# A change to a kernel

A Trainium2 kernel in raw Bass. Each change is traced through the code before it is run; then its result is given, and at the end why.

## The inputs

From the reference program:

~~~python
kernel_name = 'mk_cond_resid_d2_seqx_r2_80887e'
_drawn_inputs = setup_inputs
def setup_inputs(seed: int=0):
    np.random.seed(seed)
    _w = jnp.asarray
    def _rec_inputs():
        import jax
        import jax.numpy as jnp
        _rk = jax.random.key(seed)
        x = 0.5 + 0.2887 * jax.random.normal(jax.random.fold_in(_rk, 1), (2, 2048, 512), jnp.float32)
        _lenS = 2048 - jax.random.randint(jax.random.fold_in(_rk, 7), (2,), 0, max(1, 2048 // 4) + 1, jnp.int32)
        _lenS2 = 2048 - jax.random.randint(jax.random.fold_in(_rk, 8), (2,), 0, max(1, 2048 // 4) + 1, jnp.int32)
        condB_zX = jax.random.uniform(jax.random.fold_in(_rk, 11), (2,), jnp.float32, 0.0, 0.983423)
        condB_zY = jax.random.uniform(jax.random.fold_in(_rk, 12), (2,), jnp.float32, 0.0, 0.979075)
        condB_zR = jax.random.uniform(jax.random.fold_in(_rk, 13), (2,), jnp.float32, 0.0, 0.9968)
        itok_B_0_2 = jax.random.randint(jax.random.fold_in(_rk, 14), (2,), 0, 3, jnp.int32)
        return (x, condB_zX, condB_zY, condB_zR, itok_B_0_2)
    x, condB_zX, condB_zY, condB_zR, itok_B_0_2 = _rec_inputs()
    def _L0_cond_setup():
        import jax, jax.numpy as jnp
        import numpy as np
        key = jax.random.key(seed)
        k1, k2, k3, k4 = jax.random.split(key, 4)
        B, H, W = (64, 512, 512)
        return {'y': jax.random.uniform(k1, (B, H, W), dtype=jnp.float32), 'zX': jax.random.uniform(k2, (B, 1), dtype=jnp.float32), 'zY': jax.random.uniform(k3, (B, 1), dtype=jnp.float32), 'zR': jax.random.uniform(k4, (B, 1), dtype=jnp.float32), 'dx': 1, 'dy': 1}
    _L0_cond_all = _L0_cond_setup()
    _L0_cond_in = {k: v for k, v in _L0_cond_all.items() if k in ()}
    del _L0_cond_all
    def _L1_cond_setup():
        import jax, jax.numpy as jnp
        import numpy as np
        NEG_INF = -1e+30
        key = jax.random.key(seed)
        k1, k2, k3, k4, k5 = jax.random.split(key, 5)
        B, S, D, A = (16, 512, 512, 128)
        hidden = jax.random.normal(k1, (B, S, D), dtype=jnp.float32)
        W1 = jax.random.normal(k2, (D, A), dtype=jnp.float32) / np.sqrt(D)
        b1 = jax.random.normal(k3, (A,), dtype=jnp.float32) * 0.01
        v = jax.random.normal(k4, (A,), dtype=jnp.float32) / np.sqrt(A)
        prompt_type_ids = jax.random.randint(k5, (B,), 0, 3, dtype=jnp.int32)
        return {'hidden': hidden, 'W1': W1, 'b1': b1, 'v': v, 'prompt_type_ids': prompt_type_ids}
    _L1_cond_all = _L1_cond_setup()
    _L1_cond_in = {k: v for k, v in _L1_cond_all.items() if k in ('W1', 'b1', 'v')}
    del _L1_cond_all
    return {'x': x, 'condB_zX': condB_zX, 'condB_zY': condB_zY, 'condB_zR': condB_zR, 'itok_B_0_2': itok_B_0_2, 'L1_cond_W1': _L1_cond_in['W1'], 'L1_cond_b1': _L1_cond_in['b1'], 'L1_cond_v': _L1_cond_in['v']}
def setup_inputs(seed=0):
    import zlib
    import numpy as np
    out = dict(_drawn_inputs(seed))
    spreads = {}
    factors = {}
    for name, (base, spread) in spreads.items():
        noise = np.random.default_rng([zlib.crc32(name.encode()), seed]).standard_normal(out[name].shape)
        drawn = base * np.exp(spread * noise) if base else spread * noise
        out[name] = jnp.asarray(drawn.astype(out[name].dtype))
    for name, factor in factors.items():
        out[name] = (out[name] * factor).astype(out[name].dtype)
    return out
~~~

## The kernel

This version passes the check below. Lines that stand in the diff are not repeated here, as marked.

~~~python
from contextlib import ExitStack
import concourse.bass as bass
from concourse import mybir
NB = 2
S = 2048
D = 512
A = 128
P = 128
GB = 4
T = GB * P
NBLK = S // P
NG = S // T
TOT = NB * NBLK
GROUPS = NB * NG
DC = D // P
# ... lines 16 to 24 stand in the diff
def build(nc, x, zX, zY, zR, itok, W1, b1, v, out):
    f32, i32 = mybir.dt.float32, mybir.dt.int32
    ALU, ACT = mybir.AluOpType, mybir.ActivationFunctionType
    ctx = ExitStack()
    with ctx:
        def sb(name, shape, dt=f32):
            return ctx.enter_context(nc.sbuf_tensor(name, shape, dt))
        def pb(name):
# ... lines 33 to 39 stand in the diff
        x1T = sb("x1T", [P, RS, DC, T])
        G = sb("G", [P, RS, DC, T])
        hT = sb("hT", [A, T])
        srow = sb("srow", [P, S])
        pos = sb("pos", [P, S])
        outs = sb("outs", [P, OS, D])
        ident = sb("ident", [P, P])
        tri = sb("tri", [P, NB, P])
        bT = sb("bT", [P, DC, 2 * TOT])
        W1s = sb("W1s", [P, DC, A])
        b1s = sb("b1s", [A, 1])
        vs = sb("vs", [A, 1])
        vrep = sb("vrep", [A, P])
        z = sb("z", [P, 3, NB])
        ti = sb("ti", [P, NB], i32)
        tf = sb("tf", [P, NB])
        t = sb("t", [P, 3, NB])
        allow = sb("allow", [P, 3, NB])
        pen = sb("pen", [P, 3, NB])
        cslope = sb("cslope", [P, NB])
        cbase = sb("cbase", [P, NB])
        nzR = sb("nzR", [P, NB])
        cdia = sb("cdia", [P, NB])
        L_r = sb("L_r", [P, T + 1])
        ab = sb("ab", [P, 2, T])
        one = sb("one", [P, 1])
        cnt = sb("cnt", [P, NBLK])
        cnti = sb("cnti", [P, NBLK], i32)
        fac = sb("fac", [P, TOT])
        pooled = sb("pooled", [P, 2, D])
        vabs = sb("vabs", [A, 1])
        fast = sb("fast", [P, NB])
        fasti = sb("fasti", [P, NB], i32)
        mF = sb("mF", [P, S + 1])
        mB = sb("mB", [P, S + 1])
        LF = sb("LF", [P, S + 1])
        LB = sb("LB", [P, S + 1])
        w3 = sb("w3", [P, 3, T])
        rden = sb("rden", [P, T])
        dec = sb("dec", [P, T])
        brow = dec[0:2 * TOT, :]
        wgt = sb("wgt", [P, T])
        offd = wgt[:, 0:P]
        back = L_r
        carry = sb("carry", [P, DC])
# ... lines 85 to 96 stand in the diff
        s_tri = sem("s_tri"); s_bt = sem("s_bt"); s_vrep = sem("s_vrep"); s_bT = sem("s_bT")
        s_xs = sem("s_xs"); s_pad = sem("s_pad"); s_lr = sem("s_lr"); s_sq = sem("s_sq"); s_loc = sem("s_loc")
        s_A = sem("s_A"); s_xT = sem("s_xT"); s_fix = sem("s_fix")
        s_h = sem("s_h"); s_hT = sem("s_hT"); s_s = sem("s_s"); s_srow = sem("s_srow")
        s_G = sem("s_G"); s_bk = sem("s_bk"); s_o = sem("s_o")
        s_store = [sem(f"s_store{k}") for k in range(OS)]
        s_dve = sem("s_dve")
        s_dp = [sem(f"s_dp{n}") for n in range(NB)]
        s_dg = [sem(f"s_dg{n}") for n in range(NB)]
        s_arg = [sem(f"s_arg{n}") for n in range(NB)]
        s_exp = [sem(f"s_exp{n}") for n in range(NB)]
        s_garg = [sem(f"s_garg{n}") for n in range(NB)]
        s_gexp = [sem(f"s_gexp{n}") for n in range(NB)]
# ... lines 110 to 142 stand in the diff
            act.dma_start(b1s[:, :], b1.rearrange("(p a) -> p a", a=1)).then_inc(s_w, 16)
            act.dma_start(vs[:, :], v.rearrange("(p a) -> p a", a=1)).then_inc(s_w, 16)
            for n in range(NB):
                base = 2 * NBLK * n
                act.dma_start(brow[base:base + 1, :], x[n, 1:2, :]).then_inc(s_brow, 16)
                act.dma_start(brow[base + 1:base + NBLK, :], x[n, P - 1:S - 1:P, :]).then_inc(s_brow, 16)
                act.dma_start(brow[base + NBLK:base + 2 * NBLK - 1, :], x[n, P:S:P, :]).then_inc(s_brow, 16)
# ... lines 150 to 157 stand in the diff
                    act.wait_ge(s_loc, p - 1)
                nc.scalar.activation(xs[:, p % 2, :, 1:D + 1], src, ACT.Copy, scale=z[:, 0, p // (NBLK // 2):p // (NBLK // 2) + 1]).then_inc(s_xs, 1)
                nc.scalar.activation(sq[:, p % 2, :, :], src, ACT.Square).then_inc(s_sq, 1)
            def keep_x1T(i):
                k, b = divmod(i, GB)
                act.wait_ge(s_A, i + 1)
                if k >= RS:
                    act.wait_ge(s_bk, GB * (k - RS + 1))
                nc.scalar.activation(x1T[:, k % RS, :, b * P:(b + 1) * P],
                                     xps[i % XP][:, :].rearrange("p (c t) -> p c t", c=DC), ACT.Copy).then_inc(s_xT, 1)
            def tanh(k):
                act.wait_ge(s_h, k + 1)
                if k >= 1:
                    act.wait_ge(s_s, k)
                if k == 0:
                    act.wait_ge(s_w, 48)
                nc.scalar.activation(hT[:, :], hps[:, :], ACT.Tanh, bias=b1s[:, 0:1]).then_inc(s_hT, 1)
# ... lines 175 to 182 stand in the diff
                    return
                step = [0]
                def exp(tile):
                    step[0] += 1
                    act.wait_ge(s_garg[n], step[0])
                    nc.scalar.activation(tile, tile, ACT.Exp).then_inc(s_gexp[n], 1)
                with act.If(short[n] == 0):
                    for _ in range(NG):
                        exp(ab[:, :, :])
                    for _ in range(NG):
                        exp(ab[:, :, :])
                        exp(w3[:, :, :])
                with act.Else():
                    act.nop()
            def exp_prefix(k):
# ... lines 198 to 204 stand in the diff
                act.wait_ge(s_bkQ, j + 1)
                if j % GB == 0:
                    act.wait_ge(s_fac, j // GB + 1)
                if j >= 2:
                    act.wait_ge(s_o, j - 1)
# ... lines 210 to 246 stand in the diff
            seq = [0]
            def link(ins):
                seq[0] += 1
                ins.then_inc(s_pool, 1)
                pool.wait_ge(s_pool, seq[0])
            def reflect(p):
                pool.wait_ge(s_xs, p + 1)
                w = xs[:, p % 2]
                pool.tensor_copy(w[:, :, 0:1], w[:, :, 2:3]).then_inc(s_pad, 1)
                pool.tensor_copy(w[:, :, D + 1:D + 2], w[:, :, D - 1:D]).then_inc(s_pad, 1)
            link(pool.memset(ident[:, :], 0.0))
            link(pool.affine_select(out=ident[:, :], in_=ident[:, :], compare_op=ALU.not_equal, fill=1.0, base=0,
                                    pattern=[[-1, P]], channel_multiplier=1))
            link(pool.memset(offd, 0.0))
            for side in (1, -1):
                link(pool.affine_select(out=offd, in_=offd, compare_op=ALU.not_equal, fill=1.0, base=side,
                                        pattern=[[-1, P]], channel_multiplier=1))
            pool.nop().then_inc(s_con, 1)
            reflect(0)
            reflect(1)
            pool.memset(one[:, :], 1.0).then_inc(s_cnt, 1)
            link(pool.iota(cnti[:, :], pattern=[[P, NBLK]], base=1, channel_multiplier=1))
            pool.tensor_copy(cnt[:, :], cnti[:, :]).then_inc(s_cnt, 1)
            posi = pos[:, :].bitcast(i32)
            link(pool.iota(posi, pattern=[[1, S]], base=1, channel_multiplier=0))
            pool.tensor_copy(pos[:, :], posi).then_inc(s_pos, 1)
            for p in range(2, TOT // 2):
                reflect(p)
        @block.vector
        def _(dve):
            vec = nc.vector
            def chain(s):
                seq = [0]
                def link(ins):
                    seq[0] += 1
                    ins.then_inc(s, 1)
                    dve.wait_ge(s, seq[0])
                return link
            link = chain(s_dve)
            plink = [chain(s) for s in s_dp]
            glink = [chain(s) for s in s_dg]
            dve.wait_ge(s_small, 64)
            link(vec.tensor_tensor(cdia[:, :], z[:, 0, :], z[:, 1, :], ALU.add))
            link(vec.scalar_tensor_tensor(out=cdia[:, :], in0=cdia[:, :], scalar=-2.0, in1=z[:, 2, :], op0=ALU.mult, op1=ALU.add))
            link(vec.tensor_scalar(cdia[:, :], cdia[:, :], 1.0, None, ALU.add))
            link(vec.tensor_scalar(nzR[:, :], z[:, 2, :], -1.0, None, ALU.mult))
            dve.wait_ge(s_con, 1)
            for n in range(NB):
                link(vec.tensor_scalar(tri[:, n, :], ident[:, :], cdia[:, n:n + 1], None, ALU.mult))
                vec.scalar_tensor_tensor(out=tri[:, n, :], in0=offd, scalar=z[:, 1, n:n + 1], in1=tri[:, n, :],
                                         op0=ALU.mult, op1=ALU.add).then_inc(s_tri, 1)
            dve.wait_ge(s_tri, NB)
            def local(p):
                n = p // (NBLK // 2)
                dve.wait_ge(s_pad, 2 * (p + 1))
                if p >= 2:
                    dve.wait_ge(s_A, 2 * (p - 1))
                w = xs[:, p % 2]
                vec.tensor_tensor(loc[:, p % 2, :, :], w[:, :, 0:D], w[:, :, 2:D + 2], ALU.add).then_inc(s_lr, 1)
                dve.wait_ge(s_lr, p + 1)
                dve.wait_ge(s_sq, p + 1)
                vec.scalar_tensor_tensor(out=loc[:, p % 2, :, :], in0=sq[:, p % 2, :, :], scalar=nzR[:, n:n + 1],
                                         in1=loc[:, p % 2, :, :], op0=ALU.mult, op1=ALU.add).then_inc(s_loc, 1)
            def borders(k):
                n, g = divmod(k, NG)
                dve.wait_ge(s_xT, GB * (k + 1))
                if k == 0:
                    dve.wait_ge(s_bT, NB)
                w = x1T[:, k % RS, :, :].rearrange("p c (b t) -> p c b t", b=GB)
                for side, col in ((0, 0), (NBLK, P - 1)):
                    at = 2 * NBLK * n + side + GB * g
                    edge = w[:, :, :, col:col + 1].rearrange("p c b t -> p c (b t)")
                    vec.tensor_tensor(edge, edge, bT[:, :, at:at + GB], ALU.add).then_inc(s_fix, 1)
            def constants():
                dve.wait_ge(s_w, 48)
                vec.tensor_scalar(vrep[:, :], ident[:, :], 0.0, vs[:, 0:1], ALU.mult, ALU.add).then_inc(s_vrep, 1)
                vec.scalar_tensor_tensor(out=vabs[:, :], in0=vs[:, :], scalar=-1.0, in1=vs[:, :], op0=ALU.mult, op1=ALU.max).then_inc(s_vrep, 1)
                dve.wait_ge(s_bt, 1)
                border = lps[:, 0:DC * 2 * TOT].rearrange("p (c r) -> p c r", c=DC)
# ... lines 326 to 331 stand in the diff
                link(vec.tensor_tensor(t[:, 2, :], t[:, 0, :], t[:, 1, :], ALU.add))
                link(vec.tensor_scalar(t[:, 2, :], t[:, 2, :], -1.0, 1.0, ALU.mult, ALU.add))
                for k, flag in enumerate((1, 0, 2)):
                    link(vec.tensor_scalar(allow[:, k, :], t[:, flag, :], -1.0, 1.0, ALU.mult, ALU.add))
                link(vec.tensor_scalar(pen[:, :, :], allow[:, :, :], BIG, -BIG, ALU.mult, ALU.add))
                link(vec.tensor_tensor(cslope[:, :], t[:, 0, :], t[:, 1, :], ALU.subtract))
                link(vec.tensor_scalar(cbase[:, :], t[:, 1, :], float(S + 1), None, ALU.mult))
                link(vec.scalar_tensor_tensor(out=cbase[:, :], in0=t[:, 2, :], scalar=float(S - 1), in1=cbase[:, :],
                                              op0=ALU.mult, op1=ALU.add))
                dve.wait_ge(s_v1, 1)
                link(vec.tensor_scalar(fast[:, :], t[:, 0, :], 0.0, None, ALU.mult))
                link(vec.tensor_scalar(fast[:, :], fast[:, :], lps[:, 511:512], V_MAX, ALU.add, ALU.is_le))
                link(vec.tensor_tensor(fast[:, :], fast[:, :], t[:, 0, :], ALU.mult))
                vec.tensor_copy(fasti[:, :], fast[:, :]).then_inc(s_fast, 1)
                dve.wait_ge(s_fast, 1)
            def slot_free(k):
                if k >= RS:
                    dve.wait_ge(s_bk, GB * (k - RS + 1))
            def over_chunks(row):
                return row.rearrange("p (o t) -> p o t", o=1).to_broadcast([P, DC, T])
            def prefix_rho(k):
                n, g = divmod(k, NG)
# ... lines 354 to 364 stand in the diff
                dve.wait_ge(s_exp[n], g + 1)
                if k >= 1:
                    dve.wait_ge(s_Lc, k)
                if g == 0:
                    dve.wait_ge(s_cnt, 2)
# ... lines 370 to 388 stand in the diff
                f = fac[:, GB * k:GB * (k + 1)]
                dve.wait_ge(s_Lc, k + 1)
                lk(vec.tensor_tensor(f, lps[:, 0:GB], cnt[:, GB * g:GB * (g + 1)], ALU.mult))
                vec.reciprocal(f, f).then_inc(s_fac, 1)
                dve.wait_ge(s_fac, k + 1)
            def general(k):
                n = k // NG
                lk = glink[n]
                step = [0]
                def exp(ins):
                    step[0] += 1
                    ins.then_inc(s_garg[n], 1)
                    dve.wait_ge(s_gexp[n], step[0])
                dve.wait_ge(s_srow, k + 1)
                dve.wait_ge(s_pos, 1)
                dve.wait_ge(s_fix, 2 * (k + 1))
                dve.wait_ge(s_Lc, k)
                slot_free(k)
                for col, val in ((mF[:, 0:1], -BIG), (mB[:, S:S + 1], -BIG), (LF[:, 0:1], 0.0), (LB[:, S:S + 1], 0.0)):
                    lk(vec.memset(col, val))
                lk(vec.tensor_tensor_scan(mF[:, 1:S + 1], srow[:, :], srow[:, :], mF[:, 0:1], ALU.max, ALU.max))
                lk(vec.tensor_tensor_scan(mB[:, 0:S][:, ::-1], srow[:, ::-1], srow[:, ::-1], mB[:, S:S + 1], ALU.max, ALU.max))
                for g in range(NG):
                    o, slot = g * T, (NG * n + g) % RS
                    lk(vec.tensor_tensor(ab[:, 0, :], mF[:, o:o + T], mF[:, o + 1:o + T + 1], ALU.subtract))
                    exp(vec.tensor_tensor(ab[:, 1, :], srow[:, o:o + T], mF[:, o + 1:o + T + 1], ALU.subtract))
                    lk(vec.tensor_tensor_scan(LF[:, o + 1:o + T + 1], ab[:, 0, :], ab[:, 1, :], LF[:, o:o + 1], ALU.mult, ALU.add))
                    lk(vec.tensor_tensor(G[:, slot, :, :], x1T[:, slot, :, :], over_chunks(ab[:, 1, :]), ALU.mult))
                    for c in range(DC):
                        row = G[:, slot, c, :]
                        start = 0.0 if g == 0 else G[:, (NG * n + g - 1) % RS, c, T - 1:T]
                        lk(vec.tensor_tensor_scan(row, ab[:, 0, :], row, start, ALU.mult, ALU.add))
                for g in reversed(range(NG)):
                    o, slot = g * T, (NG * n + g) % RS
                    lk(vec.tensor_tensor(ab[:, 0, :], mB[:, o + 1:o + T + 1], mB[:, o:o + T], ALU.subtract))
                    exp(vec.tensor_tensor(ab[:, 1, :], srow[:, o:o + T], mB[:, o:o + T], ALU.subtract))
                    lk(vec.tensor_tensor_scan(LB[:, o:o + T][:, ::-1], ab[:, 0, ::-1], ab[:, 1, ::-1], LB[:, o + T:o + T + 1],
                                              ALU.mult, ALU.add))
                    src = (mF[:, o:o + T], mB[:, o + 1:o + T + 1], srow[:, o:o + T])
                    lk(vec.tensor_scalar(rden[:, :], src[0], pen[:, 0, n:n + 1], None, ALU.add))
                    for q in (1, 2):
                        lk(vec.scalar_tensor_tensor(out=rden[:, :], in0=src[q], scalar=pen[:, q, n:n + 1], in1=rden[:, :],
                                                    op0=ALU.add, op1=ALU.max))
                    for q in range(3):
                        lk(vec.tensor_tensor(w3[:, q, :], src[q], rden[:, :], ALU.subtract))
                    exp(vec.tensor_scalar(w3[:, :, :], w3[:, :, :], CLAMP, None, ALU.min))
                    for q in range(3):
                        lk(vec.tensor_scalar(w3[:, q, :], w3[:, q, :], allow[:, q, n:n + 1], None, ALU.mult))
                    lk(vec.tensor_tensor(dec[:, :], w3[:, 0, :], LF[:, o:o + T], ALU.mult))
                    lk(vec.tensor_tensor(wgt[:, :], w3[:, 1, :], LB[:, o + 1:o + T + 1], ALU.mult))
                    lk(vec.tensor_tensor(dec[:, :], dec[:, :], wgt[:, :], ALU.add))
                    lk(vec.tensor_tensor(dec[:, :], dec[:, :], w3[:, 2, :], ALU.add))
                    lk(vec.tensor_scalar(wgt[:, :], pos[:, o:o + T], cslope[:, n:n + 1], cbase[:, n:n + 1], ALU.mult, ALU.add))
                    lk(vec.tensor_tensor(dec[:, :], dec[:, :], wgt[:, :], ALU.mult))
                    lk(vec.reciprocal(rden[:, :], dec[:, :]))
                    for q in range(3):
                        lk(vec.tensor_tensor(w3[:, q, :], w3[:, q, :], rden[:, :], ALU.mult))
                    for c in range(DC):
                        row, x1row = G[:, slot, c, :], x1T[:, slot, c, :]
                        if g == NG - 1:
                            lk(vec.memset(back[:, T:T + 1], 0.0))
                        else:
                            lk(vec.tensor_copy(back[:, T:T + 1], carry[:, c:c + 1]))
                        lk(vec.tensor_tensor(back[:, 0:T], x1row, ab[:, 1, :], ALU.mult))
                        lk(vec.tensor_tensor_scan(back[:, 0:T][:, ::-1], ab[:, 0, ::-1], back[:, 0:T][:, ::-1], back[:, T:T + 1],
                                                  ALU.mult, ALU.add))
                        lk(vec.tensor_copy(carry[:, c:c + 1], back[:, 0:1]))
                        lk(vec.tensor_tensor(wgt[:, 1:T], w3[:, 0, 1:T], row[:, 0:T - 1], ALU.mult))
                        if g == 0:
                            lk(vec.memset(wgt[:, 0:1], 0.0))
                        else:
                            before = G[:, (NG * n + g - 1) % RS, c, T - 1:T]
                            lk(vec.tensor_tensor(wgt[:, 0:1], w3[:, 0, 0:1], before, ALU.mult))
                        lk(vec.tensor_tensor(dec[:, :], w3[:, 1, :], back[:, 1:T + 1], ALU.mult))
# ... lines 463 to 470 stand in the diff
                with dve.Else():
                    other(k)
            def nothing(k):
                dve.nop()
            def no_L(k):
                if k >= 1:
                    dve.wait_ge(s_Lc, k)
                vec.memset(L_r[0:1, :], 1.0).then_inc(s_L, 1)
                dve.wait_ge(s_L, k + 1)
            def scan_general(k):
                if k % NG == NG - 1:
                    general(k)
                else:
                    dve.nop()
            def one_factor(k):
                dve.wait_ge(s_Lc, k + 1)
                vec.memset(fac[:, GB * k:GB * (k + 1)], 1.0).then_inc(s_fac, 1)
            def output(j):
                dve.wait_ge(s_pl, j + 1)
                dve.wait_ge(s_bk, j + 1)
                if j >= OS:
                    dve.wait_ge(s_store[j % OS], 16 * (j // OS))
                vec.tensor_tensor(outs[:, j % OS, :], pooled[:, j % 2, :], bps[(2 * j + 1) % BP][:, :], ALU.add).then_inc(s_o, 1)
# ... lines 494 to 533 stand in the diff
                x_there(pe, p)
                pe.wait_ge(s_loc, p + 1)
                if i >= XP:
# ... lines 537 to 549 stand in the diff
                    last = mm(hps[:, :], W1s[:, c, :], x1T[:, k % RS, c, :], start=(c == 0), stop=(c == DC - 1))
# ... lines 551 to 559 stand in the diff
                    pe.wait_ge(s_fac, k)
                else:
                    pe.wait_ge(s_fast, 1)
                for b in range(GB):
                    last = nc.tensor.transpose(lps[:, b:b + 1], L_r[0:1, 1 + b * P:1 + (b + 1) * P], ident[0:1, 0:1])
                last.then_inc(s_Lc, 1)
            def bank_free(f):
                if f >= BP:
                    j, of_x1 = divmod(f - BP, 2)
# ... lines 569 to 575 stand in the diff
                    for c in range(DC):
                        last = nc.tensor.transpose(ps[:, c * P:(c + 1) * P], src[:, k % RS, c, b * P:(b + 1) * P], ident[:, :])
# ... lines 578 to 620 stand in the diff
    import numpy as np
    import concourse.bacc as bacc
    from concourse.bass_utils import run_bass_kernel_spmd
    nc = bacc.Bacc("TRN2", target_bir_lowering=False, num_devices=1)
    arrays, args = {}, []
    for name in _INS:
        a = np.ascontiguousarray(inputs[name])
        arrays[f"in_{name}"] = a
        args.append(nc.dram_tensor(f"in_{name}", a.shape, mybir.dt.from_np(a.dtype), kind="ExternalInput").ap())
    out = nc.dram_tensor("out", (NB, S, D), mybir.dt.float32, kind="ExternalOutput").ap()
    build(nc, *args, out)
    r = run_bass_kernel_spmd(nc, [arrays], core_ids=[0])
    return r.results[0]["out"]
~~~

## The check

Each version is built for the chip and then run in the instruction-level simulator with its race detector on. The run must end, and the outputs must be finite and agree with the reference within bounds. A version can fail by a data race, a semaphore race, a deadlock, NaN or inf, wrong values, a read of memory that it has not written, or a refusal by the build. The simulator fills memory that was never written with NaN and refuses most reads of bytes that still belong to an earlier tile.

## Change 1, to the kernel above

~~~diff
--- before.py
+++ after.py
@@ -16,9 +16,9 @@
 BIG = 1.0e30
 V_MAX = 20.0
 CLAMP = 80.0
-XS = 2
+XS = 4
 XP = 2
-BP = 3
+BP = 4
 OS = 4
 RS = 5
 LAG = 4
@@ -33,7 +33,7 @@
             return ctx.enter_context(nc.psum_tensor(name, [P, 512], f32))
         def sem(name):
             return ctx.enter_context(nc.semaphore(name))
-        xin = sb("xin", [P, XS, GB, D])
+        xin = sb("xin", [P, XS, 2, D])
         xs = sb("xs", [P, 2, 2, D + 2])
         loc = sb("loc", [P, 2, 2, D])
         sq = sb("sq", [P, 2, 2, D])
@@ -85,12 +85,10 @@
         xps = [pb(f"xps{k}") for k in range(XP)]
         bps = [pb(f"bps{k}") for k in range(BP)]
         hps = pb("hps")
-        sps = pb("sps")
         lps = pb("lps")
         s_x = [sem(f"s_x_slot{k}") for k in range(XS)]
         s_v1 = sem("s_v1"); s_fast = sem("s_fast"); s_cnt = sem("s_cnt"); s_L = sem("s_L"); s_Lc = sem("s_Lc"); s_fac = sem("s_fac")
         s_bkQ = sem("s_bkQ"); s_pl = sem("s_pl")
-        s_x0b = sem("s_x0b")
         s_small = sem("s_small"); s_brow = sem("s_brow"); s_w = sem("s_w")
         s_pool = sem("s_pool")
         s_con = sem("s_con"); s_pos = sem("s_pos")
@@ -110,33 +108,42 @@
         block = ctx.enter_context(nc.Block())
         @block.sync
         def _(sp):
-            def load(k):
-                n, g = divmod(k, NG)
-                if k >= XS:
-                    sp.wait_ge(s_sq, 2 * (k - XS + 1))
-                    sp.wait_ge(s_xs, 2 * (k - XS + 1))
-                    sp.wait_ge(s_A, GB * (k - XS + 1))
-                parts = ((0, 2, s_x[0]), (2, GB, s_x0b)) if k == 0 else ((0, GB, s_x[k % XS]),)
-                for b0, b1_, s in parts:
-                    src = x[n, g * T + b0 * P:g * T + b1_ * P, :].rearrange("(k p) d -> p k d", p=P)
-                    sp.dma_start(xin[:, k % XS, b0:b1_, :], src).then_inc(s, 16)
-            for k in range(GROUPS):
-                load(k)
-            for j in range(TOT):
+            def load(p):
+                if p >= XS:
+                    sp.wait_ge(s_sq, p - XS + 1)
+                    sp.wait_ge(s_xs, p - XS + 1)
+                    sp.wait_ge(s_A, 2 * (p - XS + 1))
+                n, h = divmod(p, NBLK // 2)
+                src = x[n, h * 2 * P:(h + 1) * 2 * P, :].rearrange("(k p) d -> p k d", p=P)
+                sp.dma_start(xin[:, p % XS, :, :], src).then_inc(s_x[p % XS], 16)
+            def store(j):
+                if j < 0:
+                    return
                 n, b = divmod(j, NBLK)
                 sp.wait_ge(s_o, j + 1)
                 sp.dma_start(out[n, b * P:(b + 1) * P, :], outs[:, j % OS, :]).then_inc(s_store[j % OS], 16)
+            def small(k, zz):
+                sp.dma_start(z[:, k, :], zz.rearrange("(a n) -> a n", a=1).to_broadcast([P, NB])).then_inc(s_small, 16)
+            small(0, zX)
+            load(0)
+            load(1)
+            for k in range(1, GROUPS):
+                j = GB * (k - 1 - LAG)
+                load(2 * k)
+                store(j)
+                store(j + 1)
+                load(2 * k + 1)
+                store(j + 2)
+                store(j + 3)
+            for j in range(GB * (GROUPS - 1 - LAG), TOT):
+                store(j)
             for k in range(OS):
                 sp.wait_ge(s_store[k], 16 * (TOT // OS))
         def x_there(eng, p):
-            k = p // 2
-            if p == 1:
-                eng.wait_ge(s_x0b, 16)
-            else:
-                eng.wait_ge(s_x[k % XS], 16 * (k // XS + 1))
+            eng.wait_ge(s_x[p % XS], 16 * (p // XS + 1))
         @block.scalar
         def _(act):
-            for k, zz in enumerate((zX, zY, zR)):
+            for k, zz in ((1, zY), (2, zR)):
                 act.dma_start(z[:, k, :], zz.rearrange("(a n) -> a n", a=1).to_broadcast([P, NB])).then_inc(s_small, 16)
             act.dma_start(ti[:, :], itok.rearrange("(a n) -> a n", a=1).to_broadcast([P, NB])).then_inc(s_small, 16)
             act.dma_start(W1s[:, :, :], W1.rearrange("(c p) a -> p c a", p=P)).then_inc(s_w, 16)
@@ -150,8 +157,7 @@
                 act.dma_start(brow[base + 2 * NBLK - 1:base + 2 * NBLK, :], x[n, S - 2:S - 1, :]).then_inc(s_brow, 16)
             act.wait_ge(s_small, 64)
             def scale_square(p):
-                k, h = divmod(p, 2)
-                src = xin[:, k % XS, 2 * h:2 * h + 2, :]
+                src = xin[:, p % XS, :, :]
                 x_there(act, p)
                 if p >= 2:
                     act.wait_ge(s_lr, p - 1)
@@ -175,8 +181,8 @@
             def keep_scores(k):
                 act.wait_ge(s_s, k + 1)
                 if k >= NG:
-                    act.wait_ge(s_G, k - NG + 1)
-                nc.scalar.activation(srow[:, (k % NG) * T:(k % NG + 1) * T], sps[:, :], ACT.Copy).then_inc(s_srow, 1)
+                    act.wait_ge(s_G, DC * (k - NG + 1))
+                nc.scalar.activation(srow[:, (k % NG) * T:(k % NG + 1) * T], hps[:, :], ACT.Copy).then_inc(s_srow, 1)
             def exp_general(k):
                 n, g = divmod(k, NG)
                 if g < NG - 1:
@@ -198,7 +204,7 @@
                 n, g = divmod(k, NG)
                 with act.If(short[n] != 0):
                     act.wait_ge(s_arg[n], g + 1)
-                    nc.scalar.activation(ab[:, 0, :], ab[:, 0, :], ACT.Exp).then_inc(s_exp[n], 1)
+                    nc.scalar.activation(ab[:, k % 2, :], ab[:, k % 2, :], ACT.Exp).then_inc(s_exp[n], 1)
                 with act.Else():
                     act.nop()
             def scale_pooled(j):
@@ -210,37 +216,42 @@
                 nc.scalar.activation(pooled[:, j % 2, :], bps[(2 * j) % BP][:, :], ACT.Copy, scale=fac[:, j:j + 1]).then_inc(s_pl, 1)
             scale_square(0)
             scale_square(1)
-            for k in range(GROUPS):
+            for k in range(GROUPS + 1):
                 j = GB * (k - LAG)
-                keep_x1T(GB * k)
-                if k >= 1:
-                    tanh(k - 1)
+                more = k < GROUPS
+                if more:
+                    keep_x1T(GB * k)
                 if k + 1 < GROUPS:
                     scale_square(2 * k + 2)
-                keep_x1T(GB * k + 1)
+                if more:
+                    keep_x1T(GB * k + 1)
+                if k + 1 < GROUPS:
+                    scale_square(2 * k + 3)
+                if k >= 1:
+                    tanh(k - 1)
+                if more:
+                    keep_x1T(GB * k + 2)
                 if k == 1:
                     act.wait_ge(s_fast, 1)
                     short = [act.value_load(fasti[0:1, n:n + 1]) for n in range(NB)]
                 if k >= 1:
                     keep_scores(k - 1)
                     exp_general(k - 1)
+                early = k >= LAG and k % NG != 0
+                if early:
+                    scale_pooled(j)
+                if k >= 1:
                     exp_prefix(k - 1)
-                if k >= LAG:
+                if k >= LAG and not early:
                     scale_pooled(j)
-                keep_x1T(GB * k + 2)
                 if k >= LAG:
                     scale_pooled(j + 1)
-                if k + 1 < GROUPS:
-                    scale_square(2 * k + 3)
-                keep_x1T(GB * k + 3)
+                if more:
+                    keep_x1T(GB * k + 3)
                 if k >= LAG:
                     scale_pooled(j + 2)
                     scale_pooled(j + 3)
-            tanh(GROUPS - 1)
-            keep_scores(GROUPS - 1)
-            exp_general(GROUPS - 1)
-            exp_prefix(GROUPS - 1)
-            for j in range(GB * (GROUPS - LAG), TOT):
+            for j in range(GB * (GROUPS + 1 - LAG), TOT):
                 scale_pooled(j)
         @block.gpsimd
         def _(pool):
@@ -326,6 +337,7 @@
                 for n in range(NB):
                     rows = slice(2 * NBLK * n, 2 * NBLK * (n + 1))
                     vec.tensor_scalar(bT[:, :, rows], border[:, :, rows], z[:, 1, n:n + 1], None, ALU.mult).then_inc(s_bT, 1)
+            def flags():
                 link(vec.tensor_copy(tf[:, :], ti[:, :]))
                 link(vec.tensor_scalar(t[:, 0, :], tf[:, :], 0.0, None, ALU.is_equal))
                 link(vec.tensor_scalar(t[:, 1, :], tf[:, :], 1.0, None, ALU.is_equal))
@@ -354,11 +366,12 @@
                 lk = plink[n]
                 o = g * T
                 dve.wait_ge(s_srow, k + 1)
+                rho = ab[:, k % 2, :]
                 if g == 0:
-                    lk(vec.memset(ab[:, 0, 0:1], 0.0))
-                    vec.tensor_tensor(ab[:, 0, 1:T], srow[:, 0:T - 1], srow[:, 1:T], ALU.subtract).then_inc(s_arg[n], 1)
+                    lk(vec.memset(rho[:, 0:1], 0.0))
+                    vec.tensor_tensor(rho[:, 1:T], srow[:, 0:T - 1], srow[:, 1:T], ALU.subtract).then_inc(s_arg[n], 1)
                 else:
-                    vec.tensor_tensor(ab[:, 0, :], srow[:, o - 1:o + T - 1], srow[:, o:o + T], ALU.subtract).then_inc(s_arg[n], 1)
+                    vec.tensor_tensor(rho, srow[:, o - 1:o + T - 1], srow[:, o:o + T], ALU.subtract).then_inc(s_arg[n], 1)
             def prefix_L(k):
                 n, g = divmod(k, NG)
                 lk = plink[n]
@@ -370,19 +383,18 @@
                     lk(vec.memset(L_r[:, 0:1], 0.0))
                 else:
                     lk(vec.tensor_copy(L_r[:, 0:1], L_r[:, T:T + 1]))
-                vec.tensor_tensor_scan(L_r[:, 1:T + 1], ab[:, 0, :], one[:, 0:1].to_broadcast([P, T]), L_r[:, 0:1],
+                vec.tensor_tensor_scan(L_r[:, 1:T + 1], ab[:, k % 2, :], one[:, 0:1].to_broadcast([P, T]), L_r[:, 0:1],
                                        ALU.mult, ALU.add).then_inc(s_L, 1)
                 dve.wait_ge(s_L, k + 1)
             def prefix_scan(k):
                 n, g = divmod(k, NG)
-                lk = plink[n]
                 slot_free(k)
                 dve.wait_ge(s_fix, 2 * (k + 1))
                 for c in range(DC):
                     start = 0.0 if g == 0 else G[:, (k - 1) % RS, c, T - 1:T]
-                    last = vec.tensor_tensor_scan(G[:, k % RS, c, :], ab[:, 0, :], x1T[:, k % RS, c, :], start, ALU.mult, ALU.add)
-                    lk(last) if c < DC - 1 else last.then_inc(s_G, 1)
-                dve.wait_ge(s_G, k + 1)
+                    vec.tensor_tensor_scan(G[:, k % RS, c, :], ab[:, k % 2, :], x1T[:, k % RS, c, :], start,
+                                           ALU.mult, ALU.add).then_inc(s_G, 1)
+                dve.wait_ge(s_G, DC * (k + 1))
             def prefix_factor(k):
                 n, g = divmod(k, NG)
                 lk = plink[n]
@@ -463,8 +475,8 @@
                         lk(vec.tensor_tensor(row, w3[:, 2, :], x1row, ALU.mult))
                         lk(vec.tensor_tensor(row, row, wgt[:, :], ALU.add))
                         lk(vec.tensor_tensor(row, row, dec[:, :], ALU.add))
-                vec.memset(carry[:, 0:1], 0.0).then_inc(s_G, NG)
-                dve.wait_ge(s_G, k + 1)
+                vec.memset(carry[:, 0:1], 0.0).then_inc(s_G, NG * DC)
+                dve.wait_ge(s_G, DC * (k + 1))
             def branch(k, short_path, other):
                 with dve.If(short[k // NG] != 0):
                     short_path(k)
@@ -494,40 +506,39 @@
             local(0)
             local(1)
             constants()
-            short = [dve.value_load(fasti[0:1, n:n + 1]) for n in range(NB)]
-            for k in range(GROUPS):
+            for k in range(GROUPS + 1):
                 j = GB * (k - LAG)
                 if k >= 1:
-                    branch(k - 1, prefix_rho, scan_general)
+                    borders(k - 1)
+                if k >= 2:
+                    branch(k - 2, prefix_L, no_L)
+                    branch(k - 2, prefix_scan, nothing)
                 if k + 1 < GROUPS:
                     local(2 * k + 2)
+                    if k == 0:
+                        flags()
+                        short = [dve.value_load(fasti[0:1, n:n + 1]) for n in range(NB)]
+                    local(2 * k + 3)
+                if k >= 1:
+                    branch(k - 1, prefix_rho, scan_general)
                 if k >= LAG:
                     output(j)
-                if k >= 1:
-                    branch(k - 1, prefix_L, no_L)
+                if k >= 2:
+                    branch(k - 2, prefix_factor, one_factor)
                 if k >= LAG:
                     output(j + 1)
-                borders(k)
-                if k >= LAG:
                     output(j + 2)
-                if k + 1 < GROUPS:
-                    local(2 * k + 3)
-                if k >= 1:
-                    branch(k - 1, prefix_scan, nothing)
-                    branch(k - 1, prefix_factor, one_factor)
-                if k >= LAG:
                     output(j + 3)
-            branch(GROUPS - 1, prefix_rho, scan_general)
             branch(GROUPS - 1, prefix_L, no_L)
             branch(GROUPS - 1, prefix_scan, nothing)
-            branch(GROUPS - 1, prefix_factor, one_factor)
-            for j in range(GB * (GROUPS - LAG), TOT):
+            for j in range(GB * (GROUPS + 1 - LAG), TOT):
+                if j == TOT - GB:
+                    branch(GROUPS - 1, prefix_factor, one_factor)
                 output(j)
         @block.tensor
         def _(pe):
             mm = nc.tensor.matmul
             def stencil(i):
-                k, b = divmod(i, GB)
                 n = i // NBLK
                 p = i // 2
                 ps = xps[i % XP]
@@ -537,13 +548,13 @@
                     pe.wait_ge(s_xT, i - XP + 1)
                 for c in range(DC):
                     to = ps[:, c * P:(c + 1) * P]
-                    mm(to, xin[:, k % XS, b, c * P:(c + 1) * P], tri[:, n, :], start=True, stop=False)
+                    mm(to, xin[:, p % XS, i % 2, c * P:(c + 1) * P], tri[:, n, :], start=True, stop=False)
                     last = mm(to, loc[:, p % 2, i % 2, c * P:(c + 1) * P], ident[:, :], is_transpose=True, start=False, stop=True)
                 last.then_inc(s_A, 1)
             def w1_product(k):
                 pe.wait_ge(s_fix, 2 * (k + 1))
                 if k >= 1:
-                    pe.wait_ge(s_hT, k)
+                    pe.wait_ge(s_srow, k)
                 else:
                     pe.wait_ge(s_w, 48)
                 for c in range(DC):
@@ -551,9 +562,7 @@
                 last.then_inc(s_h, 1)
             def scores(k):
                 pe.wait_ge(s_hT, k + 1)
-                if k >= 1:
-                    pe.wait_ge(s_srow, k)
-                mm(sps[:, :], vrep[:, :], hT[:, :], start=True, stop=True).then_inc(s_s, 1)
+                mm(hps[:, :], vrep[:, :], hT[:, :], start=True, stop=True).then_inc(s_s, 1)
             def turn_L(k):
                 pe.wait_ge(s_L, k + 1)
                 if k >= 1:
@@ -569,7 +578,7 @@
                     pe.wait_ge(s_o if of_x1 else s_pl, j + 1)
             def go_back(j):
                 k, b = divmod(j, GB)
-                pe.wait_ge(s_G, k + 1)
+                pe.wait_ge(s_G, DC * (k + 1))
                 for half, (src, done) in enumerate(((G, s_bkQ), (x1T, s_bk))):
                     bank_free(2 * j + half)
                     ps = bps[(2 * j + half) % BP]
@@ -578,43 +587,42 @@
                     last.then_inc(done, 1)
             pe.wait_ge(s_con, 1)
             pe.wait_ge(s_tri, NB)
-            for k in range(GROUPS):
+            for k in range(GROUPS + 1):
                 j = GB * (k - LAG)
-                stencil(GB * k)
-                if k == 0:
-                    pe.wait_ge(s_brow, 128)
-                    for c in range(DC):
-                        last = nc.tensor.transpose(lps[:, c * 2 * TOT:(c + 1) * 2 * TOT], brow[:, c * P:(c + 1) * P],
-                                                   ident[0:2 * TOT, 0:2 * TOT])
-                    last.then_inc(s_bt, 1)
+                more = k < GROUPS
+                if more:
+                    stencil(GB * k)
+                    if k == 0:
+                        pe.wait_ge(s_brow, 128)
+                        for c in range(DC):
+                            last = nc.tensor.transpose(lps[:, c * 2 * TOT:(c + 1) * 2 * TOT], brow[:, c * P:(c + 1) * P],
+                                                       ident[0:2 * TOT, 0:2 * TOT])
+                        last.then_inc(s_bt, 1)
+                    stencil(GB * k + 1)
                 if k >= 1:
                     w1_product(k - 1)
-                stencil(GB * k + 1)
+                if k >= 2:
+                    turn_L(k - 2)
+                if more:
+                    stencil(GB * k + 2)
+                    if k == 0:
+                        pe.wait_ge(s_vrep, 2)
+                        pe.wait_ge(s_cnt, 2)
+                        pe.wait_ge(s_bT, NB)
+                        mm(lps[:, 511:512], one[:, 0:1].to_broadcast([A, P]), vabs[:, :], start=True, stop=True).then_inc(s_v1, 1)
                 if k >= 1:
                     scores(k - 1)
                 if k >= LAG:
                     go_back(j)
-                stencil(GB * k + 2)
-                if k == 0:
-                    pe.wait_ge(s_vrep, 2)
-                    pe.wait_ge(s_cnt, 2)
-                    pe.wait_ge(s_bT, NB)
-                    mm(lps[:, 511:512], one[:, 0:1].to_broadcast([A, P]), vabs[:, :], start=True, stop=True).then_inc(s_v1, 1)
-                if k >= LAG:
                     go_back(j + 1)
-                stencil(GB * k + 3)
+                if more:
+                    stencil(GB * k + 3)
                 if k >= LAG:
                     go_back(j + 2)
-                if k >= 1:
-                    turn_L(k - 1)
-                if k >= LAG:
                     go_back(j + 3)
-            w1_product(GROUPS - 1)
-            scores(GROUPS - 1)
-            j = GB * (GROUPS - LAG)
-            go_back(j)
-            turn_L(GROUPS - 1)
-            for j in range(j + 1, TOT):
+            for j in range(GB * (GROUPS + 1 - LAG), TOT):
+                if j == TOT - GB:
+                    turn_L(GROUPS - 1)
                 go_back(j)
 _INS = ["x", "condB_zX", "condB_zY", "condB_zR", "itok_B_0_2", "L1_cond_W1", "L1_cond_b1", "L1_cond_v"]
 def kernel(**inputs):
~~~

### Trace

1. The hunks, in order.
- Constants: XS 2→4, BP 3→4; LAG 4, OS 4 and RS 5 stand.
- `xin` becomes [P, XS, 2, D].
- `sps` and `s_x0b` go; `s_x` has four semaphores.
- SP: `load(p)` per pair of blocks, `small` loads zX, and stores are interleaved with loads. `x_there` is indexed by pair.
- ACT: two z loads remain; `scale_square` uses `xin[:, p % XS]`; `keep_scores` reads `hps` and counts `s_G` in DC units; `exp_prefix` uses `ab[:, k % 2]`; the main loop is reordered and runs GROUPS + 1 trips.
- DVE: `flags()` is split from `constants()`; rho alternates halves of `ab`; scans increment `s_G` once per chunk; `general` increments it by NG * DC; the main loop is reordered.
- PE: the stencil is indexed by pair; scores go to `hps`; `w1_product` waits on `s_srow`; `go_back` counts DC units; the main loop is reordered.

2. Space. `xin` was 2·4·512·4 = 16384 bytes per partition and is now 4·2·512·4 = 16384. PSUM was 2+3+1+1+1 = 8 banks and is now xps 2 + bps 4 + hps + lps = 8, which is what the Trainium skill's PSUM page gives per partition. Both fit.

3. `s_small` is raised from two queues now: zX from SP, and zY, zR and ti from ACT. That is 4·16 = 64, and the printed waits ask for 64. The full sum is needed, so no partial arrival can meet it.

4. Does sharing `hps` lose a reader? `w1_product(k)` waits `s_srow` ≥ k, so `keep_scores(k-1)` has read the bank. `scores(k)` waits `s_hT` ≥ k+1, so `tanh(k)` has read it. `keep_scores(k)` waits `s_s` ≥ k+1. The four accesses form one chain, closed by those waits.

5. Does `ab` get overwritten early? `prefix_rho(k)` runs on DVE trip k+1. `prefix_L(k)` and `prefix_scan(k)` run on trip k+2, ahead of `prefix_rho(k+1)`. The scan ends with `dve.wait_ge(s_G, DC * (k + 1))`, so its reads are finished. The ACT Exp sits between through `s_arg` and `s_exp`. The four scans write different rows `G[:, k % RS, c, :]`, and each start value was covered by the previous group's `s_G` wait. Closed.

6. `s_G` totals: four scans of 4 give 16 per batch; `general` adds NG * DC = 16. `go_back(0)` asks 4, and `keep_scores(4)` asks 4. The units agree on both paths.

7. `lps`: `turn_L(k)` waits `s_fac` ≥ k (or `s_fast` for k = 0), and the factor for k-1 is done on DVE trip k+1, while `turn_L(k)` is on PE trip k+2. `flags()` waits `s_v1`, whose matmul waits `s_bT`. Closed.

8. First trips of the loads. `load(0)` to `load(3)` wait for nothing. `load(4)` waits `s_sq` ≥ 1, `s_xs` ≥ 1, `s_A` ≥ 2: ACT and PE have finished with pair 0 in slot 0. Pair 11 is slot 3, the third use, so `x_there(act, 11)` waits `s_x[3]` ≥ 16·(11//4 + 1) = 48, which only the increments of loads 3, 7 and 11 can reach.
On ACT trip 0 `scale_square(2)` and `scale_square(3)` need `local(0)` and `local(1)`, which DVE does before its loop. `local(3)` needs `s_A` ≥ 4, hence stencil(3), which needs `keep_x1T(1)`; ACT issues that before `scale_square(3)`. The first trips run.

9. Middle trips with stores. Question: can a store on SP hold back a load that the store itself depends on? SP executes its waits in queue order. For SP k = 1..4, `j = GB * (k - 1 - LAG)` is -16, -12, -8, -4; the largest store index is -4 + 3 = -1, so every store returns at `if j < 0`. Loads 2 to 9 are issued freely.
SP k = 5: j = 4·(5 - 1 - 4) = 0. The queue then holds `load(10)`, `store(0)`, `store(1)`, `load(11)`. `store(0)` executes `sp.wait_ge(s_o, 1)`. Therefore `load(11)` is not issued until `s_o` ≥ 2.

10. Who raises `s_o` to 1? Only `output(0)`, through `.then_inc(s_o, 1)`. It runs on DVE when `k >= LAG`, trip 4, with j = 0, and waits `s_pl` ≥ 1. `s_pl` is raised by `scale_pooled(0)` on ACT, also at trip 4, the first with `k >= LAG`.

11. ACT trip 4, in program order: `keep_x1T(16)`, `scale_square(10)`, `keep_x1T(17)`, `scale_square(11)`, `tanh(3)`, `keep_x1T(18)`, `keep_scores(3)`, `exp_general(3)`, `exp_prefix(3)`, `scale_pooled(0)`. Here `early` is false since 4 % NG = 0, but even an early call would come after `scale_square(2 * k + 3)`. `scale_square(11)` begins with `x_there(act, 11)`, the wait for 48 on `s_x[3]`.
So ACT waits for `load(11)`; `load(11)` stands behind `store(0)` on SP; `store(0)` waits for `output(0)`; `output(0)` waits for `scale_pooled(0)`; that stands behind `scale_square(11)` on ACT. This is a closed cycle.

12. Is there any way out? DVE closes it a second time: on trip 4 `local(2 * k + 3)` = `local(11)` precedes `output(j)`, and it waits `s_pad` ≥ 24, which Pool's `reflect(11)` supplies only after `s_xs` ≥ 12, from `scale_square(11)`. Neither `short` value matters, as `scale_square`, `local` and `output` are unconditional. No other queue loads `xin`. Slot depth does not help: XS = 4 would admit `load(11)` once pair 7 is consumed, but the instruction is never reached. `load(10)` is issued before the stores, so trip 4 gets as far as `scale_square(11)` and no further.
In the earlier order every load preceded every store on SP, so stores could not hold loads back.

13. Remaining places, briefly. PE trip 4's `go_back(0)` needs `s_G` ≥ 4, available on the short path from DVE trip 2. In the tail, `turn_L(7)` comes before `go_back(28)` on PE and `prefix_factor(7)` before `output(28)` on DVE, with outputs up to 27 needing `s_fac` ≥ 7 at most; no further cycle there. The omitted DVE lines before `local(0)` cannot raise `s_o`, which needs `output`.

14. Weighing: buffer sharing and the `s_G` units hold, and no earlier race is visible in trips 0 to 3. The SP, ACT and DVE cycle at pair 11 is independent of data and timing, so it is met on every schedule. The forecast is a hang with SP waiting `s_o` ≥ 1 and ACT waiting `s_x[3]` ≥ 48.

Verdict before the run: it deadlocks (chance of passing: 3 in 100).

### Result

The version deadlocked.

~~~text
DeadlockException: Deadlock detected!
simulate(): machine quiescent with 50 timeline(s) still parked — deadlock:
  core 0 I-2769: parked on SemWait { wait: SyncWait { sync_type: semaphore, id: 131, ant_name: Some("s_hT"), wait_mode: sem_ge_imm, wait_value: Some(4), wait_reg: None }, receive_overhead_ns: 29 }
  core 0 I-2787: parked on DeviceAcqu
~~~

## Trying a fix

Step 11 found it: `scores(3)` parks on `s_hT` ≥ 4 since `tanh(3)` follows `scale_square(11)`; the second entry is cut. Stores must follow both loads. Likewise, on the general path `go_back(0)` precedes `stencil(19)`, needed by `local(11)` before `general(3)`; the stencil goes first.

~~~diff
--- before.py
+++ after.py
@@ -131,7 +131,7 @@
                 j = GB * (k - 1 - LAG)
                 load(2 * k)
+                load(2 * k + 1)
                 store(j)
                 store(j + 1)
-                load(2 * k + 1)
                 store(j + 2)
                 store(j + 3)
@@ -613,10 +613,9 @@
                 if k >= 1:
                     scores(k - 1)
+                if more:
+                    stencil(GB * k + 3)
                 if k >= LAG:
                     go_back(j)
                     go_back(j + 1)
-                if more:
-                    stencil(GB * k + 3)
-                if k >= LAG:
                     go_back(j + 2)
                     go_back(j + 3)
~~~

Stores 0 to 3 now need only outputs of trip 4, whose last pair, 11, is already queued. `load(12)` belongs to trip 5, and `store(4)` precedes `load(14)`. `stencil(19)` needs only `keep_x1T(17)` and pair 9, so `local(11)` and then `general(3)` can finish before `go_back(0)`. No count or space total changes. The remaining risk is a race in the reordered loops or in left-out lines, which the deadlock hid; a pass is more likely. Chance of passing: 80 in 100.

The patched version passed the check.

The pass confirms the SP order: `load(11)` is issued before `store(0)`, which cures the cycle. Stores `j` and `j + 1` give up their place between two loads. "Stores must follow both loads" is too strong: issuing the loads a group further ahead also breaks the cycle. The `stencil(GB * k + 3)` hunk, not tested alone, is unproven; `general(3)` before `local(11)` would also serve there. The patched version was not run on a chip.

## Why change 1 failed

The rule comes from the code: SP meets the waits in its stream in order, so a load written after a store is not issued until that store's wait passes. In the starting kernel all loads preceded all stores.

The same rule covers the slip mended on PE, which rests on the code and on no run: a wait for an engine's result may not stand ahead of work which that engine needs first. It bites where `short[0]` is 0. In the starting kernel DVE ran `general(3)` before `local(10)` and `local(11)`.

A chip would hang too: the Trainium skill's hang page names unsatisfiable semaphore waits as a cause.

The trace in hindsight. Steps 9 to 11 decided it, with the right cause. Step 12 adds DVE's own block, `local(11)` before `output(0)`, which holds by the code. The trace did not predict the printed wait, but it follows: PE passes `stencil(18)`, whose `s_xT` ≥ 17 is met by `keep_x1T(16)`, and then parks in `scores(3)`. The patched version's pass also supports the `hps`, `ab` and `s_G` closures of steps 4 to 6, in the simulator only and on the paths that its inputs take. Step 13 follows `go_back(0)` on the short path alone; the trace did not name the hazard of the general path for batch 0.

To carry over. When loads and output stores are interleaved on one queue, find for each load the last store ahead of it, and check that its producing chain does not pass, on any engine's program order, behind a consumer of that load. Ask the same of any other wait that a reordering moves ahead of work on its queue: does the engine that raises the count need that work first? Repeat the check for every branch that can produce the awaited result.
